# First full version of the fused cross-attention and mixture-of-experts block, written with hand-placed semaphores on five engines

A Trainium2 kernel in raw Bass, reviewed for correctness before it was run.

## The reference

~~~python
import numpy as np
import jax
import jax.numpy as jnp
def _softmax(x, axis=-1):
    return jax.nn.softmax(x, axis=axis)
def _gelu(x):
    return jax.nn.gelu(x, approximate=True)
def _silu(x):
    return jax.nn.silu(x)
def _sigmoid(x):
    return jax.nn.sigmoid(x)
def _layernorm(x, axis=-1, eps=1e-05):
    m = jnp.mean(x, axis=axis, keepdims=True)
    v = jnp.var(x, axis=axis, keepdims=True)
    return (x - m) / jnp.sqrt(v + eps)
def _scatter_add(tgt, idx, src, axis=0):
    return tgt.at[idx].add(src)
def _segment_sum(src, seg, n):
    return jax.ops.segment_sum(src, seg, n)
kernel_name = 'mk_xattn_ffn_d1_seqx_r4_d457e2'
def setup_inputs(seed: int=0):
    np.random.seed(seed)
    _w = jnp.asarray
    def _rec_inputs():
        import jax
        import jax.numpy as jnp
        _rk = jax.random.key(seed)
        x = 7.22e-05 + 1 * jax.random.normal(jax.random.fold_in(_rk, 1), (4, 512, 512), jnp.float32)
        _lenS = 512 - jax.random.randint(jax.random.fold_in(_rk, 7), (4,), 0, max(1, 512 // 4) + 1, jnp.int32)
        _lenS2 = 512 - jax.random.randint(jax.random.fold_in(_rk, 8), (4,), 0, max(1, 512 // 4) + 1, jnp.int32)
        _ctx_1024P = jax.random.normal(jax.random.fold_in(_rk, 11), (4, 16, 256), jnp.float32)
        _ctx_1024c = jax.random.dirichlet(jax.random.fold_in(_rk, 511), 0.3 * jnp.ones((16,), jnp.float32), (4, 512))
        _ctx_1024t = jnp.einsum('bsk,bkd->bsd', _ctx_1024c, _ctx_1024P)
        _ctx_1024t = _ctx_1024t * jax.lax.rsqrt(jnp.mean(jnp.square(_ctx_1024t)) + 1e-12) * 0.953939
        ctx_1024 = 2.81802e-05 + 1.00001 * (_ctx_1024t + 0.3 * jax.random.normal(jax.random.fold_in(_rk, 611), (4, 512, 256), jnp.float32))
        return (x, ctx_1024)
    x, ctx_1024 = _rec_inputs()
    def _L0_xattn_setup():
        import jax, jax.numpy as jnp
        import numpy as np
        key = jax.random.key(seed)
        ks = jax.random.split(key, 6)
        B, L, N, C, D = (8, 128, 512, 256, 128)
        return {'teacher_logits': jax.random.normal(ks[0], (B, L, N), dtype=jnp.float32), 'teacher_features': jax.random.normal(ks[1], (B, N, C), dtype=jnp.float32), 'Wq': jax.random.normal(ks[2], (D, C), dtype=jnp.float32) * (1.0 / np.sqrt(C)), 'bq': jnp.zeros((D,), dtype=jnp.float32), 'Wk': jax.random.normal(ks[3], (D, C), dtype=jnp.float32) * (1.0 / np.sqrt(C)), 'bk': jnp.zeros((D,), dtype=jnp.float32)}
    _L0_xattn_all = _L0_xattn_setup()
    _L0_xattn_in = {k: v for k, v in _L0_xattn_all.items() if k in ('Wq', 'bq', 'Wk', 'bk')}
    del _L0_xattn_all
    def _L0_ffn_setup():
        import jax, jax.numpy as jnp
        import numpy as np
        B, S, H = (2, 256, 512)
        E, K = (8, 2)
        I = 352
        IS = 1408
        WSCALE = 0.02
        key = jax.random.key(seed)
        ks = jax.random.split(key, 9)
        f32 = jnp.float32
        return {'hidden_states': jax.random.normal(ks[0], (B, S, H), dtype=f32), 'gate_w': jax.random.normal(ks[1], (E, H), dtype=f32) * WSCALE, 'w_gate': jax.random.normal(ks[2], (E, H, I), dtype=f32) * WSCALE, 'w_up': jax.random.normal(ks[3], (E, H, I), dtype=f32) * WSCALE, 'w_down': jax.random.normal(ks[4], (E, I, H), dtype=f32) * WSCALE, 'sw_gate': jax.random.normal(ks[5], (H, IS), dtype=f32) * WSCALE, 'sw_up': jax.random.normal(ks[6], (H, IS), dtype=f32) * WSCALE, 'sw_down': jax.random.normal(ks[7], (IS, H), dtype=f32) * WSCALE, 'shared_gate_w': jax.random.normal(ks[8], (H, 1), dtype=f32) * WSCALE}
    _L0_ffn_all = _L0_ffn_setup()
    _L0_ffn_in = {k: v for k, v in _L0_ffn_all.items() if k in ('gate_w', 'w_gate', 'w_up', 'w_down', 'sw_gate', 'sw_up', 'sw_down', 'shared_gate_w')}
    del _L0_ffn_all
    return {'x': x, 'ctx_1024': ctx_1024, 'L0_xattn_Wq': _L0_xattn_in['Wq'], 'L0_xattn_bq': _L0_xattn_in['bq'], 'L0_xattn_Wk': _L0_xattn_in['Wk'], 'L0_xattn_bk': _L0_xattn_in['bk'], 'L0_ffn_gate_w': _L0_ffn_in['gate_w'], 'L0_ffn_w_gate': _L0_ffn_in['w_gate'], 'L0_ffn_w_up': _L0_ffn_in['w_up'], 'L0_ffn_w_down': _L0_ffn_in['w_down'], 'L0_ffn_sw_gate': _L0_ffn_in['sw_gate'], 'L0_ffn_sw_up': _L0_ffn_in['sw_up'], 'L0_ffn_sw_down': _L0_ffn_in['sw_down'], 'L0_ffn_shared_gate_w': _L0_ffn_in['shared_gate_w']}
def reference(x, ctx_1024, L0_xattn_Wq, L0_xattn_bq, L0_xattn_Wk, L0_xattn_bk, L0_ffn_gate_w, L0_ffn_w_gate, L0_ffn_w_up, L0_ffn_w_down, L0_ffn_sw_gate, L0_ffn_sw_up, L0_ffn_sw_down, L0_ffn_shared_gate_w):
    import jax
    import jax.numpy as jnp
    def _L0_xattn_ref(teacher_logits, teacher_features, Wq, bq, Wk, bk):
        import jax, jax.numpy as jnp
        import numpy as np
        query = jnp.einsum('bnc,dc->bnd', teacher_features, Wq) + bq
        key = jnp.einsum('bnc,dc->bnd', teacher_features, Wk) + bk
        energy = jnp.einsum('bnd,bmd->bnm', query, key)
        attention = jax.nn.softmax(energy, axis=-1)
        x_m = jnp.einsum('bln,bmn->blm', teacher_logits, attention)
        return x_m
    def _L0_ffn_ref(hidden_states, gate_w, w_gate, w_up, w_down, sw_gate, sw_up, sw_down, shared_gate_w):
        import jax, jax.numpy as jnp
        import numpy as np
        B, S, H = (2, 256, 512)
        E, K = (8, 2)
        I = 352
        IS = 1408
        WSCALE = 0.02
        x = hidden_states
        logits = jnp.einsum('bsh,eh->bse', x, gate_w)
        probs = jax.nn.softmax(logits, axis=-1)
        top_w, top_i = jax.lax.top_k(probs, K)
        top_w = top_w / jnp.sum(top_w, axis=-1, keepdims=True)
        onehot = jax.nn.one_hot(top_i, E, dtype=x.dtype)
        combine = jnp.einsum('bsk,bske->bse', top_w, onehot)
        g = jnp.einsum('bsh,ehi->besi', x, w_gate)
        u = jnp.einsum('bsh,ehi->besi', x, w_up)
        h = jax.nn.silu(g) * u
        expert_out = jnp.einsum('besi,eih->besh', h, w_down)
        moe_out = jnp.einsum('besh,bse->bsh', expert_out, combine)
        sh = jax.nn.silu(x @ sw_gate) * (x @ sw_up)
        shared_out = sh @ sw_down
        shared_gate = jax.nn.sigmoid(x @ shared_gate_w)
        return moe_out + shared_out * shared_gate
    x = x + _L0_xattn_ref(_layernorm(x, axis=-1), ctx_1024, L0_xattn_Wq, L0_xattn_bq, L0_xattn_Wk, L0_xattn_bk)
    x = x + _L0_ffn_ref(_layernorm(x, axis=-1), L0_ffn_gate_w, L0_ffn_w_gate, L0_ffn_w_up, L0_ffn_w_down, L0_ffn_sw_gate, L0_ffn_sw_up, L0_ffn_sw_down, L0_ffn_shared_gate_w)
    return x
_drawn_inputs = setup_inputs
def setup_inputs(seed=0):
    import zlib
    import numpy as np
    out = dict(_drawn_inputs(seed))
    spreads = {'L0_xattn_bq': (0.0, 0.1), 'L0_xattn_bk': (0.0, 0.8)}
    factors = {'L0_ffn_gate_w': 2.869, 'L0_ffn_shared_gate_w': 7.884}
    for name, (base, spread) in spreads.items():
        noise = np.random.default_rng([zlib.crc32(name.encode()), seed]).standard_normal(out[name].shape)
        drawn = base * np.exp(spread * noise) if base else spread * noise
        out[name] = jnp.asarray(drawn.astype(out[name].dtype))
    for name, factor in factors.items():
        out[name] = (out[name] * factor).astype(out[name].dtype)
    return out
~~~

## The kernel

A first version; none has passed the check yet.

The kernel computes layer norm, cross-attention mixing, a second layer norm, top-2 expert routing and a gated shared expert in one launch, keeping all rows resident in SBUF. Large matmuls use high/low fp16 or bf16 splits, so that three fast passes stand in for an fp32 product. Batches are software-pipelined: attention for batch b+1 overlaps the second norm and routing of batch b. Expert and shared weights stream through a two-slot staging buffer, and the idle vector engine primes the counters so that the loops need no special first trip.

~~~python
from contextlib import ExitStack
import concourse.bass as bass
from concourse import mybir
ALU = mybir.AluOpType
ACT = mybir.ActivationFunctionType
AX = mybir.AxisListType
F32 = mybir.dt.float32
F16 = mybir.dt.float16
BF16 = mybir.dt.bfloat16
P = 128
HI, LO = 0, 1
PAIRS = ((HI, HI), (HI, LO), (LO, HI))
TOP_K = 2
ROUTE_STEPS = 11
GATE, UP, DOWN = 0, 1, 2
def build_xattn_moe(nc, x, ctx_in, w_q, b_q, w_k, b_k, gate_w, w_gate, w_up, w_down,
                    sw_gate, sw_up, sw_down, shared_gate_w, out, combine_dram):
    B, S, H = x.shape
    C = ctx_in.shape[2]
    E, _, I = w_gate.shape
    IS = sw_gate.shape[1]
    D = w_q.shape[0]
    RT = S // P
    KC = H // P
    CC = C // P
    EG = IS // I
    NG = E // EG + 1
    UT = IS // P
    NL = E + 1
    NC = NG * EG
    assert D == P and S == H and EG * I == IS and UT * P == IS and E % EG == 0
    EPS = 1e-5
    ATT_SCALE = 1024.0
    TURNS = CC + 2 * KC
    pieces = []
    for j in range(UT):
        cut, at = [], j * P
        while at < (j + 1) * P:
            e = at // I
            end = min((e + 1) * I, (j + 1) * P)
            cut.append((at - j * P, end - j * P, e))
            at = end
        pieces.append(cut)
    def legal(p0, p1):
        while p0 < p1:
            most = {0: 128, 32: 32, 64: 64, 96: 32}[p0]
            yield p0, min(p1, p0 + most)
            p0 = min(p1, p0 + most)
    with ExitStack() as stack:
        def sb(name, shape, dt):
            return stack.enter_context(nc.sbuf_tensor(name, shape, dt))
        def sem(name):
            return stack.enter_context(nc.semaphore(name))
        bank = [stack.enter_context(nc.psum_tensor(f"bank{i}", [P, 512], F32)) for i in range(8)]
        turn_ps = bank[0:2]
        q_ps, k_ps = bank[2], bank[3]
        energy_ps = bank[4:6]
        mix_ps = bank[6:8]
        gate_ps = [bank[0], bank[2]]
        up_ps = [bank[1], bank[3]]
        out_ps = bank[4:8]
        rows = sb("rows", [P, B * RT * H], F32)
        hT = sb("hT", [P, 2, KC, B * S], F16)
        weights = sb("weights", [P, UT, 2, 3, 512], BF16)
        staging = sb("staging", [P, 2, 3, 512], F32)
        ctx_sb = sb("ctx_sb", [P, RT, C], F32)
        normed = sb("normed", [P, RT, H], F32)
        xnT = sb("xnT", [P, 2, KC, S], F16)
        expo = sb("expo", [P, RT, S], F32)
        combineT = sb("combineT", [NC, B * S], F32)
        attn_space = sb("attn_space", [P, 2 * RT * S], F16)
        attn = attn_space[:, :].rearrange("p (a t n) -> p a t n", a=2, t=RT)
        front = attn_space[:, :].bitcast(F32)
        ctxT = front[:, 0:CC * S].rearrange("p (c n) -> p c n", c=CC)
        qT = front[:, CC * S:CC * S + S]
        kT = front[:, CC * S + S:CC * S + 2 * S]
        combine_b = expo
        silu_sb, prod = normed[:, 0:2, :], normed[:, 2:4, :]
        hidden = xnT[:, :, :, :].rearrange("p a c n -> p (a c n)")[:, 0:6 * S].bitcast(BF16).rearrange(
            "p (r a n) -> p r a n", r=3, a=2)
        wqk = sb("wqk", [P, 2, C], F32)
        wqkT = sb("wqkT", [P, 2, CC, P], F32)
        bqk = sb("bqk", [P, 2], F32)
        gw_rows = sb("gw_rows", [NL, H], F32)
        gw_rest = sb("gw_rest", [P, 2, KC, NL], F32)
        gw3 = sb("gw3", [P, KC, 3, NL], BF16)
        ident = sb("ident", [P, P], F32)
        before = sb("before", [P, E, E], F32)
        minus_half = sb("minus_half", [P, RT], F32)
        stats = sb("stats", [P, 2, RT, 6], F32)
        mean_var = sb("mean_var", [P, 2, RT, 2], F32)
        var_eps = sb("var_eps", [P, 2, RT], F32)
        rstd = sb("rstd", [P, 2, RT], F32)
        neg_max = sb("neg_max", [P, RT], F32)
        exp_sum = sb("exp_sum", [P, RT], F32)
        sum_scaled = sb("sum_scaled", [P, RT], F32)
        inv_sum = sb("inv_sum", [P, RT], F32)
        logits = sb("logits", [P, RT, NL], F32)
        top = sb("top", [P, RT], F32)
        exp_in = sb("exp_in", [P, RT, NL], F32)
        exp_out = sb("exp_out", [P, RT, NL], F32)
        soft_sum = sb("soft_sum", [P, RT], F32)
        soft_inv = sb("soft_inv", [P, RT], F32)
        probs = sb("probs", [P, RT, E], F32)
        compared = wqk[:, :, :].rearrange("p a (t e j) -> p a t e j", t=RT, e=E)
        greater, equal = compared[:, 0], compared[:, 1]
        rank = sb("rank", [P, RT, E], F32)
        top_sum = sb("top_sum", [P, RT], F32)
        top_inv = sb("top_inv", [P, RT], F32)
        gate_den = sb("gate_den", [P, RT], F32)
        gate_val = sb("gate_val", [P, RT], F32)
        combine = sb("combine", [P, RT, NC], F32)
        prime = sb("prime", [P, 1], F32)
        x0_loaded, x_rest_loaded = sem("x0_loaded"), sem("x_rest_loaded")
        ctx_loaded = sem("ctx_loaded")
        wqk_loaded, gw_loaded = sem("wqk_loaded"), sem("gw_loaded")
        staged = [sem("staged0"), sem("staged1")]
        combine_stored = [sem(f"combine_stored{b}") for b in range(B)]
        combine_loaded, out_stored = sem("combine_loaded"), sem("out_stored")
        consts_zeroed, consts_ready = sem("consts_zeroed"), sem("consts_ready")
        wqk_turned, wqkT_ready = sem("wqk_turned"), sem("wqkT_ready")
        gw_turned, gw_step = sem("gw_turned"), sem("gw_step")
        stats_done, aggr_done = [sem("stats_done1"), sem("stats_done2")], [sem("aggr_done1"), sem("aggr_done2")]
        var_ready, rstd_ready = [sem("var_ready1"), sem("var_ready2")], [sem("rstd_ready1"), sem("rstd_ready2")]
        normed_ready = [sem("normed_ready1"), sem("normed_ready2")]
        turned = sem("turned")
        ctxT_ready, qk_done, qk_ready = sem("ctxT_ready"), sem("qk_done"), sem("qk_ready")
        xhi_ready, xlo_ready = sem("xhi_ready"), sem("xlo_ready")
        energy_done, max_ready, exp_done = sem("energy_done"), sem("max_ready"), sem("exp_done")
        sum_ready, inv_ready = sem("sum_ready"), sem("inv_ready")
        ahi_ready, alo_ready = sem("ahi_ready"), sem("alo_ready")
        mix_done, added = sem("mix_done"), sem("added")
        hhi_ready, hlo_ready = sem("hhi_ready"), sem("hlo_ready")
        logits_done, logits_read = sem("logits_done"), sem("logits_read")
        r_step, exp_in_ready, r_exp = sem("r_step"), sem("exp_in_ready"), sem("r_exp")
        combine_ready, combine_turned, combineT_ready = sem("combine_ready"), sem("combine_turned"), sem("combineT_ready")
        high_split, split = sem("high_split"), sem("split")
        gate_done, up_done, down_done = sem("gate_done"), sem("up_done"), sem("down_done")
        silu_ready, prod_ready = sem("silu_ready"), sem("prod_ready")
        scaled, hid_hi, hid_lo = sem("scaled"), sem("hid_hi"), sem("hid_lo")
        block_summed = sem("block_summed")
        PRIME_ADDED, PRIME_HLO, PRIME_READ, PRIME = 2, 1, 1, 1
        def row_tile(b, i):
            return rows[:, bass.ds((b * RT + i) * H, H)]
        def first_turn(b):
            return 0 if isinstance(b, int) and b == 0 else b * TURNS - KC
        def h_turn(b, last):
            return b * TURNS + CC + KC if last else b * TURNS + 2 * (CC + KC)
        block = stack.enter_context(nc.Block())
        @block.sync
        def _(sp):
            rows_t = rows[:, :].rearrange("p (t h) -> p t h", h=H)
            def load_rows(b0, b1, x_sem):
                sp.dma_start(rows_t[:, b0 * RT:b1 * RT, :],
                             x[b0:b1].rearrange("b (t p) h -> p (b t) h", p=P)).then_inc(x_sem, 16)
            load_rows(0, 1, x0_loaded)
            sp.dma_start(wqk[:, 0, :], w_q).then_inc(wqk_loaded, 16)
            sp.dma_start(wqk[:, 1, :], w_k).then_inc(wqk_loaded, 16)
            sp.dma_start(bqk[:, 0:1], b_q.rearrange("(p a) -> p a", a=1)).then_inc(wqk_loaded, 16)
            sp.dma_start(bqk[:, 1:2], b_k.rearrange("(p a) -> p a", a=1)).then_inc(wqk_loaded, 16)
            sp.dma_start(gw_rows[0:E, :], gate_w).then_inc(gw_loaded, 16)
            sp.dma_start(gw_rows[E:NL, :], shared_gate_w.rearrange("h a -> a h")).then_inc(gw_loaded, 16)
            load_rows(1, B, x_rest_loaded)
            def load_unit_tile(g, j):
                n = g * UT + j
                if n >= 2:
                    sp.wait_ge(split, n - 1)
                slot = n % 2
                if g < NG - 1:
                    for kind, w in ((GATE, w_gate), (UP, w_up)):
                        dst = staging[:, slot, kind, :].rearrange("p (k u) -> p k u", k=KC)
                        for p0, p1, e in pieces[j]:
                            u0 = j * P + p0 - e * I
                            src = w[g * EG + e, :, u0:u0 + p1 - p0].rearrange("(k p) u -> p k u", p=P)
                            sp.dma_start(dst[:, :, p0:p1], src).then_inc(staged[slot], 16)
                    src = w_down.rearrange("e i h -> (e i) h")[(g * UT + j) * P:(g * UT + j + 1) * P, :]
                else:
                    for kind, w in ((GATE, sw_gate), (UP, sw_up)):
                        sp.dma_start(staging[:, slot, kind, :].rearrange("p (k u) -> p k u", k=KC),
                                     w[:, j * P:(j + 1) * P].rearrange("(k p) u -> p k u", p=P)
                                     ).then_inc(staged[slot], 16)
                    src = sw_down[j * P:(j + 1) * P, :]
                sp.dma_start(staging[:, slot, DOWN, :], src).then_inc(staged[slot], 16)
            def load_group(g):
                for j in range(UT):
                    load_unit_tile(g, j)
            load_group(0)
            for b in range(B):
                sp.wait_ge(combineT_ready, PRIME_READ + b + 1)
                sp.dma_start(combine_dram[:, b * S:(b + 1) * S],
                             combineT[:, b * S:(b + 1) * S]).then_inc(combine_stored[b], 16)
            for g in range(NG):
                for t in range(B):
                    n = g * B + t
                    if g == 0:
                        sp.wait_ge(combine_stored[t], 16)
                    if n == 0:
                        sp.wait_ge(alo_ready, RT * B)
                    else:
                        sp.wait_ge(scaled, UT * n)
                    src = combine_dram[g * EG:(g + 1) * EG, t * S:(t + 1) * S]
                    sp.dma_start(combine_b[:, :, :], src.partition_broadcast(P)).then_inc(combine_loaded, 16)
                if g < NG - 1:
                    load_group(g + 1)
            for t in range(B):
                sp.wait_ge(block_summed, PRIME + B * (NG - 1) + t + 1)
                sp.dma_start(out[t].rearrange("(t p) h -> p t h", p=P),
                             rows_t[:, t * RT:(t + 1) * RT, :]).then_inc(out_stored, 16)
            sp.wait_ge(out_stored, 16 * B)
        @block.gpsimd
        def _(pool):
            nc.gpsimd.memset(ident[:, :], 0.0).then_inc(consts_zeroed, 1)
            nc.gpsimd.memset(before[:, :, :], 1.0).then_inc(consts_zeroed, 1)
            nc.gpsimd.memset(minus_half[:, :], -0.5).then_inc(consts_ready, 1)
            pool.wait_ge(consts_zeroed, 2)
            nc.gpsimd.affine_select(out=ident[:, :], in_=ident[:, :], compare_op=ALU.not_equal, fill=1.0,
                                    base=0, pattern=[[-1, P]], channel_multiplier=1).then_inc(consts_ready, 1)
            nc.gpsimd.affine_select(out=before[:, :, :], in_=before[:, :, :], compare_op=ALU.is_gt, fill=0.0,
                                    base=0, pattern=[[1, E], [-1, E]], channel_multiplier=0).then_inc(consts_ready, 1)
            arrived = [0, 0]
            def split_unit_tile(g, j):
                slot = (g * UT + j) % 2
                n_dmas = 3 if g == NG - 1 else 1 + 2 * len(pieces[j])
                arrived[slot] += 16 * n_dmas
                pool.wait_ge(staged[slot], arrived[slot])
                if g > 0:
                    pool.wait_ge(down_done, PRIME + UT * (B * g - 1) + j + 1)
                nc.gpsimd.tensor_copy(weights[:, j, HI, :, :], staging[:, slot, :, :]).then_inc(high_split, 1)
                pool.wait_ge(high_split, g * UT + j + 1)
                nc.gpsimd.tensor_tensor(weights[:, j, LO, :, :], staging[:, slot, :, :], weights[:, j, HI, :, :],
                                        ALU.subtract).then_inc(split, 1)
            def inverse_deviation(which, b):
                pool.wait_ge(var_ready[which], b + 1)
                nc.gpsimd.tensor_tensor(rstd[:, which, :], var_eps[:, which, :], minus_half[:, :],
                                        ALU.pow).then_inc(rstd_ready[which], 1)
            pool.wait_ge(consts_ready, 3)
            inverse_deviation(0, 0)
            j = 0
            for b in range(B):
                if b + 1 < B:
                    inverse_deviation(0, b + 1)
                inverse_deviation(1, b)
                for _ in range(3):
                    if j < UT:
                        split_unit_tile(0, j)
                        j += 1
            for g in range(1, NG):
                for j in range(UT):
                    split_unit_tile(g, j)
        @block.scalar
        def _(act):
            def load_context(b):
                src = ctx_in[0] if isinstance(b, int) else ctx_in[bass.ds(b, 1)].rearrange("b s c -> (b s) c")
                act.dma_start(ctx_sb[:, :, :], src.rearrange("(t p) c -> p t c", p=P)).then_inc(ctx_loaded, 16)
            def context_turned(b):
                for c in range(CC):
                    act.wait_ge(turned, first_turn(b) + c + 1)
                    nc.scalar.copy(ctxT[:, c, :], turn_ps[c % 2][:, :]).then_inc(ctxT_ready, 1)
            def project(b):
                for i, ps in enumerate((q_ps, k_ps)):
                    act.wait_ge(qk_done, 2 * b + i + 1)
                    nc.scalar.activation((qT, kT)[i], ps[:, :], ACT.Identity,
                                         bias=bqk[:, i:i + 1]).then_inc(qk_ready, 1)
            def x_high(b):
                for c in range(KC):
                    act.wait_ge(turned, first_turn(b) + CC + c + 1)
                    nc.scalar.copy(xnT[:, HI, c, :], turn_ps[c % 2][:, :]).then_inc(xhi_ready, 1)
            def exponentials(b, first):
                for n in range(RT):
                    act.wait_ge(max_ready, RT * b + n + 1)
                    if not first:
                        act.wait_ge(alo_ready, RT * b - RT + n + 1)
                    nc.scalar.activation(expo[:, n, :], energy_ps[n % 2][:, :], ACT.Exp,
                                         bias=neg_max[:, n:n + 1],
                                         accum_out=exp_sum[:, n:n + 1]).then_inc(exp_done, 1)
            def h_high(b, last):
                for c in range(KC):
                    act.wait_ge(turned, h_turn(b, last) + c + 1)
                    nc.scalar.copy(hT[:, HI, c, bass.ds(b * S, S)], turn_ps[c % 2][:, :]).then_inc(hhi_ready, 1)
            def attn_high(b):
                act.wait_ge(inv_ready, b + 1)
                for n in range(RT):
                    nc.scalar.activation(attn[:, HI, n, :], expo[:, n, :], ACT.Copy,
                                         scale=inv_sum[:, n:n + 1]).then_inc(ahi_ready, 1)
            def router_exp(b):
                act.wait_ge(exp_in_ready, b + 1)
                nc.scalar.activation(exp_out[:, :, :], exp_in[:, :, :], ACT.Exp).then_inc(r_exp, 1)
            load_context(0)
            act.wait_ge(wqk_turned, 1)
            nc.scalar.copy(wqkT[:, :, :, :].rearrange("p a c d -> p (a c d)"),
                           q_ps[:, :]).then_inc(wqkT_ready, 1)
            act.wait_ge(wqk_loaded, 64)
            context_turned(0)
            project(0)
            x_high(0)
            exponentials(0, True)
            attn_high(0)
            with act.Fori(0, B - 1) as b:
                load_context(b + 1)
                context_turned(b + 1)
                project(b + 1)
                x_high(b + 1)
                exponentials(b + 1, False)
                h_high(b, False)
                attn_high(b + 1)
                router_exp(b)
            h_high(B - 1, True)
            router_exp(B - 1)
            with act.Fori(0, NG * B) as n:
                for j in range(UT):
                    act.wait_ge(gate_done, n * UT + j + 1)
                    act.wait_ge(prod_ready, n * UT + PRIME + max(0, j - 1))
                    nc.scalar.activation(silu_sb[:, j % 2, :], gate_ps[j % 2][:, :],
                                         ACT.Silu).then_inc(silu_ready, 1)
                    act.wait_ge(scaled, n * UT + j + 1)
                    act.wait_ge(down_done, n * UT + PRIME + max(0, j - 2))
                    nc.scalar.copy(hidden[:, j % 3, HI, :], prod[:, j % 2, :]).then_inc(hid_hi, 1)
        @block.vector
        def _(dve):
            def statistics(which, b):
                for i in range(RT):
                    op = nc.vector.bn_stats(stats[:, which, i, :], row_tile(b, i))
                op.then_inc(stats_done[which], 1)
                dve.wait_ge(stats_done[which], b + 1)
                for i in range(RT):
                    op = nc.vector.bn_aggr(mean_var[:, which, i, :], stats[:, which, i, :])
                op.then_inc(aggr_done[which], 1)
                dve.wait_ge(aggr_done[which], b + 1)
                nc.vector.tensor_scalar(var_eps[:, which, :], mean_var[:, which, :, 1], EPS, None,
                                        ALU.add).then_inc(var_ready[which], 1)
            def normalize(which, b):
                dve.wait_ge(rstd_ready[which], b + 1)
                for i in range(RT):
                    op = nc.vector.tensor_scalar(normed[:, i, :], row_tile(b, i), mean_var[:, which, i, 0:1],
                                                 rstd[:, which, i:i + 1], ALU.subtract, ALU.mult)
                op.then_inc(normed_ready[which], 1)
            def x_low(b):
                for c in range(KC):
                    dve.wait_ge(xhi_ready, KC * b + c + 1)
                    nc.vector.tensor_tensor(xnT[:, LO, c, :], turn_ps[c % 2][:, :], xnT[:, HI, c, :],
                                            ALU.subtract).then_inc(xlo_ready, 1)
            def row_max(b):
                for n in range(RT):
                    dve.wait_ge(energy_done, RT * b + n + 1)
                    nc.vector.tensor_reduce(neg_max[:, n:n + 1], energy_ps[n % 2][:, :], AX.X, ALU.max,
                                            negate=True).then_inc(max_ready, 1)
            def inverse_sums(b):
                dve.wait_ge(exp_done, RT * b + RT)
                nc.vector.tensor_scalar(sum_scaled[:, :], exp_sum[:, :], 1.0 / ATT_SCALE, None,
                                        ALU.mult).then_inc(sum_ready, 1)
                dve.wait_ge(sum_ready, b + 1)
                nc.vector.reciprocal(inv_sum[:, :], sum_scaled[:, :]).then_inc(inv_ready, 1)
            def attn_low(b):
                for n in range(RT):
                    dve.wait_ge(ahi_ready, RT * b + n + 1)
                    nc.vector.scalar_tensor_tensor(out=attn[:, LO, n, :], in0=expo[:, n, :],
                                                   scalar=inv_sum[:, n:n + 1], in1=attn[:, HI, n, :],
                                                   op0=ALU.mult, op1=ALU.subtract).then_inc(alo_ready, 1)
            def add_mix(b):
                for i in range(RT):
                    dve.wait_ge(mix_done, RT * b + i + 1)
                    nc.vector.scalar_tensor_tensor(out=row_tile(b, i), in0=mix_ps[i % 2][:, :],
                                                   scalar=1.0 / ATT_SCALE, in1=row_tile(b, i),
                                                   op0=ALU.mult, op1=ALU.add).then_inc(added, 1)
            def h_low(b):
                for c in range(KC):
                    dve.wait_ge(hhi_ready, KC * b + c + 1)
                    cols = bass.ds(b * S, S)
                    nc.vector.tensor_tensor(hT[:, LO, c, cols], turn_ps[c % 2][:, :], hT[:, HI, c, cols],
                                            ALU.subtract).then_inc(hlo_ready, 1)
            def route(b):
                taken = [0]
                def step(op):
                    taken[0] += 1
                    op.then_inc(r_step, 1)
                    dve.wait_ge(r_step, ROUTE_STEPS * b + taken[0])
                def over_tile(a):
                    return a[:, :].unsqueeze(2).broadcast_to([P, RT, E])
                dve.wait_ge(logits_done, b + 1)
                parts = q_ps[:, 0:RT * 3 * NL].rearrange("p (t a e) -> p t e a", t=RT, a=3)
                nc.vector.tensor_reduce(logits[:, :, :], parts, AX.X, ALU.add).then_inc(logits_read, 1)
                dve.wait_ge(logits_read, PRIME_READ + b + 1)
                step(nc.vector.tensor_reduce(top[:, :], logits[:, :, 0:E], AX.X, ALU.max))
                nc.vector.tensor_scalar(exp_in[:, :, E], logits[:, :, E], -1.0, None, ALU.mult)
                nc.vector.tensor_tensor(exp_in[:, :, 0:E], logits[:, :, 0:E], over_tile(top),
                                        ALU.subtract).then_inc(exp_in_ready, 1)
                dve.wait_ge(r_exp, b + 1)
                nc.vector.tensor_scalar(gate_den[:, :], exp_out[:, :, E], 1.0, None, ALU.add)
                step(nc.vector.tensor_reduce(soft_sum[:, :], exp_out[:, :, 0:E], AX.X, ALU.add))
                nc.vector.reciprocal(gate_val[:, :], gate_den[:, :])
                step(nc.vector.reciprocal(soft_inv[:, :], soft_sum[:, :]))
                nc.vector.tensor_copy(combine[:, :, E:NC],
                                      gate_val[:, :].unsqueeze(2).broadcast_to([P, RT, NC - E]))
                step(nc.vector.tensor_tensor(probs[:, :, :], exp_out[:, :, 0:E], over_tile(soft_inv), ALU.mult))
                for i in range(RT):
                    p_other = probs[:, i, :].unsqueeze(1).broadcast_to([P, E, E])
                    p_own = probs[:, i, :].unsqueeze(2).broadcast_to([P, E, E])
                    nc.vector.tensor_tensor(greater[:, i, :, :], p_other, p_own, ALU.is_gt)
                    op = nc.vector.tensor_tensor(equal[:, i, :, :], p_other, p_own, ALU.is_equal)
                step(op)
                step(nc.vector.tensor_tensor(equal.rearrange("p t e j -> p t (e j)"),
                                             equal.rearrange("p t e j -> p t (e j)"),
                                             before[:, :, :].rearrange("p e j -> p (e j)").unsqueeze(1)
                                             .broadcast_to([P, RT, E * E]), ALU.mult))
                step(nc.vector.tensor_tensor(greater.rearrange("p t e j -> p (t e j)"),
                                             greater.rearrange("p t e j -> p (t e j)"),
                                             equal.rearrange("p t e j -> p (t e j)"), ALU.add))
                step(nc.vector.tensor_reduce(rank[:, :, :], greater, AX.X, ALU.add))
                step(nc.vector.scalar_tensor_tensor(out=rank[:, :, :], in0=rank[:, :, :], scalar=TOP_K - 0.5,
                                                    in1=probs[:, :, :], op0=ALU.is_lt, op1=ALU.mult))
                step(nc.vector.tensor_reduce(top_sum[:, :], rank[:, :, :], AX.X, ALU.add))
                step(nc.vector.reciprocal(top_inv[:, :], top_sum[:, :]))
                nc.vector.tensor_tensor(combine[:, :, 0:E], rank[:, :, :], over_tile(top_inv),
                                        ALU.mult).then_inc(combine_ready, 1)
                assert taken[0] == ROUTE_STEPS
                dve.wait_ge(combine_turned, b + 1)
                nc.vector.tensor_copy(combineT[:, bass.ds(b * S, S)], k_ps[0:NC, :]).then_inc(combineT_ready, 1)
            nc.vector.memset(prime[:, :], 0.0).then_inc(added, PRIME_ADDED)
            nc.vector.memset(prime[:, :], 0.0).then_inc(hlo_ready, PRIME_HLO)
            nc.vector.memset(prime[:, :], 0.0).then_inc(logits_read, PRIME_READ)
            nc.vector.memset(prime[:, :], 0.0).then_inc(combineT_ready, PRIME_READ)
            nc.vector.memset(prime[:, :], 0.0).then_inc(silu_ready, PRIME)
            nc.vector.memset(prime[:, :], 0.0).then_inc(prod_ready, PRIME)
            nc.vector.memset(prime[:, :], 0.0).then_inc(down_done, PRIME)
            nc.vector.memset(prime[:, :], 0.0).then_inc(block_summed, PRIME)
            dve.wait_ge(x0_loaded, 16)
            statistics(0, 0)
            normalize(0, 0)
            gw_ps = k_ps[:, 0:KC * NL].rearrange("p (k e) -> p k e", k=KC)
            dve.wait_ge(gw_turned, 1)
            nc.vector.tensor_copy(gw3[:, :, 0, :], gw_ps).then_inc(gw_step, 1)
            dve.wait_ge(gw_step, 1)
            nc.vector.tensor_tensor(gw_rest[:, 0, :, :], gw_ps, gw3[:, :, 0, :], ALU.subtract).then_inc(gw_step, 1)
            dve.wait_ge(gw_step, 2)
            nc.vector.tensor_copy(gw3[:, :, 1, :], gw_rest[:, 0, :, :]).then_inc(gw_step, 1)
            dve.wait_ge(gw_step, 3)
            nc.vector.tensor_tensor(gw_rest[:, 1, :, :], gw_rest[:, 0, :, :], gw3[:, :, 1, :],
                                    ALU.subtract).then_inc(gw_step, 1)
            dve.wait_ge(gw_step, 4)
            nc.vector.tensor_copy(gw3[:, :, 2, :], gw_rest[:, 1, :, :]).then_inc(gw_step, 1)
            x_low(0)
            row_max(0)
            inverse_sums(0)
            attn_low(0)
            dve.wait_ge(x_rest_loaded, 16)
            dve.wait_ge(consts_ready, 3)
            with dve.Fori(0, B - 1) as b:
                statistics(0, b + 1)
                normalize(0, b + 1)
                add_mix(b)
                statistics(1, b)
                x_low(b + 1)
                normalize(1, b)
                row_max(b + 1)
                h_low(b)
                inverse_sums(b + 1)
                attn_low(b + 1)
                route(b)
            add_mix(B - 1)
            statistics(1, B - 1)
            normalize(1, B - 1)
            h_low(B - 1)
            route(B - 1)
            with dve.Fori(0, NG) as g:
                with dve.Fori(0, B) as t:
                    n = g * B + t
                    for j in range(UT):
                        dve.wait_ge(up_done, n * UT + j + 1)
                        dve.wait_ge(silu_ready, n * UT + PRIME + j + 1)
                        nc.vector.tensor_tensor(prod[:, j % 2, :], silu_sb[:, j % 2, :], up_ps[j % 2][:, :],
                                                ALU.mult).then_inc(prod_ready, 1)
                        dve.wait_ge(prod_ready, n * UT + PRIME + j + 1)
                        if j == 0:
                            dve.wait_ge(combine_loaded, n * 16 + 16)
                        for p0, p1, e in pieces[j]:
                            for a, z in legal(p0, p1):
                                op = nc.vector.tensor_tensor(prod[a:z, j % 2, :], prod[a:z, j % 2, :],
                                                             combine_b[a:z, e, :], ALU.mult)
                        op.then_inc(scaled, 1)
                        dve.wait_ge(hid_hi, n * UT + j + 1)
                        nc.vector.tensor_tensor(hidden[:, j % 3, LO, :], prod[:, j % 2, :], hidden[:, j % 3, HI, :],
                                                ALU.subtract).then_inc(hid_lo, 1)
                    dve.wait_ge(down_done, n * UT + PRIME + UT)
                    for i in range(RT):
                        op = nc.vector.tensor_tensor(row_tile(t, i), out_ps[i][:, :], row_tile(t, i), ALU.add)
                    op.then_inc(block_summed, 1)
        @block.tensor
        def _(pe):
            def turn_context(b):
                pe.wait_ge(ctx_loaded, 16 * b + 16)
                for c in range(CC):
                    for i in range(RT):
                        op = nc.tensor.transpose(turn_ps[c % 2][:, i * P:(i + 1) * P],
                                                 ctx_sb[:, i, c * P:(c + 1) * P], ident[:, :])
                    op.then_inc(turned, 1)
            def project(b):
                for i, ps in enumerate((q_ps, k_ps)):
                    for c in range(CC):
                        if i == 0:
                            pe.wait_ge(ctxT_ready, CC * b + c + 1)
                        op = nc.tensor.matmul(ps[:, :], wqkT[:, i, c, :], ctxT[:, c, :],
                                              start=(c == 0), stop=(c == CC - 1))
                    op.then_inc(qk_done, 1)
            def turn_x(b):
                pe.wait_ge(normed_ready[0], b + 1)
                for c in range(KC):
                    if c >= 2:
                        pe.wait_ge(xlo_ready, KC * b + c - 1)
                    for i in range(RT):
                        op = nc.tensor.transpose(turn_ps[c % 2][:, i * P:(i + 1) * P],
                                                 normed[:, i, c * P:(c + 1) * P], ident[:, :])
                    op.then_inc(turned, 1)
            def energies(b, first):
                pe.wait_ge(qk_ready, 2 * b + 2)
                for n in range(RT):
                    if not (first and n < 2):
                        pe.wait_ge(exp_done, RT * b + n - 1)
                    nc.tensor.matmul(energy_ps[n % 2][:, :], qT[:, n * P:(n + 1) * P], kT,
                                     start=True, stop=True).then_inc(energy_done, 1)
            def mix(b):
                pe.wait_ge(xlo_ready, KC * b + KC)
                pe.wait_ge(alo_ready, RT * b + RT)
                for i in range(RT):
                    pe.wait_ge(added, RT * b + PRIME_ADDED + i - 1)
                    for c in range(KC):
                        for s, (xp, ap) in enumerate(PAIRS):
                            op = nc.tensor.matmul(mix_ps[i % 2][:, :], xnT[:, xp, c, i * P:(i + 1) * P],
                                                  attn[:, ap, c, :], start=(c == 0 and s == 0),
                                                  stop=(c == KC - 1 and s == len(PAIRS) - 1))
                    op.then_inc(mix_done, 1)
            def turn_h(b, last):
                pe.wait_ge(normed_ready[1], b + 1)
                for c in range(KC):
                    if c >= 2 or last:
                        pe.wait_ge(hlo_ready, KC * b + PRIME_HLO + c - 1)
                    else:
                        pe.wait_ge(xlo_ready, KC * b + KC + c + 3)
                    for i in range(RT):
                        op = nc.tensor.transpose(turn_ps[c % 2][:, i * P:(i + 1) * P],
                                                 normed[:, i, c * P:(c + 1) * P], ident[:, :])
                    op.then_inc(turned, 1)
            def route(b):
                pe.wait_ge(hlo_ready, KC * b + PRIME_HLO + KC)
                pe.wait_ge(logits_read, b + PRIME_READ)
                for i in range(RT):
                    for c in range(KC):
                        for part in (HI, LO):
                            op = nc.tensor.matmul(q_ps[:, i * 3 * NL:(i + 1) * 3 * NL],
                                                  hT[:, part, c, bass.ds(b * S + i * P, P)],
                                                  gw3[:, c, :, :].rearrange("p a e -> p (a e)"),
                                                  start=(c == 0 and part == HI), stop=(c == KC - 1 and part == LO))
                op.then_inc(logits_done, 1)
                pe.wait_ge(combine_ready, b + 1)
                for i in range(RT):
                    op = nc.tensor.transpose(k_ps[0:NC, i * P:(i + 1) * P], combine[:, i, :], ident[:, :])
                op.then_inc(combine_turned, 1)
            pe.wait_ge(consts_ready, 3)
            pe.wait_ge(wqk_loaded, 64)
            for i in range(2):
                for c in range(CC):
                    op = nc.tensor.transpose(q_ps[:, (i * CC + c) * P:(i * CC + c + 1) * P],
                                             wqk[:, i, c * P:(c + 1) * P], ident[:, :])
            op.then_inc(wqk_turned, 1)
            pe.wait_ge(gw_loaded, 32)
            for c in range(KC):
                op = nc.tensor.transpose(k_ps[:, c * NL:(c + 1) * NL], gw_rows[:, c * P:(c + 1) * P],
                                         ident[0:NL, 0:NL])
            op.then_inc(gw_turned, 1)
            turn_context(0)
            pe.wait_ge(wqkT_ready, 1)
            pe.wait_ge(gw_step, 5)
            project(0)
            turn_x(0)
            energies(0, True)
            with pe.Fori(0, B - 1) as b:
                mix(b)
                turn_context(b + 1)
                pe.wait_ge(logits_read, b + PRIME_READ)
                pe.wait_ge(combineT_ready, b + PRIME_READ)
                project(b + 1)
                turn_x(b + 1)
                energies(b + 1, False)
                turn_h(b, False)
                route(b)
            mix(B - 1)
            turn_h(B - 1, True)
            route(B - 1)
            pe.wait_ge(combineT_ready, B + PRIME_READ)
            with pe.Fori(0, NG) as g:
                with pe.Fori(0, B) as t:
                    n = g * B + t
                    def gate_and_up(j):
                        pe.wait_ge(split, g * UT + j + 1)
                        for kind, banks, done, free in ((GATE, gate_ps, gate_done, silu_ready),
                                                        (UP, up_ps, up_done, prod_ready)):
                            pe.wait_ge(free, n * UT + PRIME + max(0, j - 1))
                            for c in range(KC):
                                for s, (wp, hp) in enumerate(PAIRS):
                                    op = nc.tensor.matmul(banks[j % 2][:, :],
                                                          weights[:, j, wp, kind, c * P:(c + 1) * P],
                                                          hT[:, hp, c, bass.ds(t * S, S)],
                                                          start=(c == 0 and s == 0),
                                                          stop=(c == KC - 1 and s == len(PAIRS) - 1))
                            op.then_inc(done, 1)
                    def down(j):
                        pe.wait_ge(hid_lo, n * UT + j + 1)
                        if j == 0:
                            pe.wait_ge(block_summed, n + PRIME)
                        for i in range(RT):
                            for s, (hp, wp) in enumerate(PAIRS):
                                op = nc.tensor.matmul(out_ps[i][:, :], hidden[:, j % 3, hp, i * P:(i + 1) * P],
                                                      weights[:, j, wp, DOWN, :], start=(j == 0 and s == 0),
                                                      stop=(j == UT - 1 and s == len(PAIRS) - 1))
                        op.then_inc(down_done, 1)
                    for j in range(UT + 2):
                        if j < UT:
                            gate_and_up(j)
                        if j >= 2:
                            down(j - 2)
_INS = ["x", "ctx_1024", "L0_xattn_Wq", "L0_xattn_bq", "L0_xattn_Wk", "L0_xattn_bk", "L0_ffn_gate_w",
        "L0_ffn_w_gate", "L0_ffn_w_up", "L0_ffn_w_down", "L0_ffn_sw_gate", "L0_ffn_sw_up", "L0_ffn_sw_down",
        "L0_ffn_shared_gate_w"]
def kernel(**inputs):
    import numpy as np
    import concourse.bacc as bacc
    from concourse.bass_utils import run_bass_kernel_spmd
    nc = bacc.Bacc("TRN2", target_bir_lowering=False, num_devices=1)
    arrays, args = {}, []
    for name in _INS:
        a = np.ascontiguousarray(inputs[name])
        arrays[name] = a
        args.append(nc.dram_tensor(name, a.shape, mybir.dt.from_np(a.dtype), kind="ExternalInput").ap())
    shape = inputs["x"].shape
    out = nc.dram_tensor("out", shape, F32, kind="ExternalOutput").ap()
    combine_dram = nc.dram_tensor("combine_dram", (12, shape[0] * shape[1]), F32, kind="Internal").ap()
    build_xattn_moe(nc, *args, out, combine_dram)
    r = run_bass_kernel_spmd(nc, [arrays], core_ids=[0])
    return r.results[0]["out"]
~~~

## The check

The check is the build for the chip, then a run in the instruction-level simulator with its race detector on. The run must end, and the outputs must be finite and agree with the reference within bounds. The ways it can end:

A. it passes
B. a data race: two accesses to the same memory (SBUF, PSUM or DRAM) that nothing orders, a PSUM bank conflict among them
C. a semaphore race: a wait that different increments can meet, or an increment or clear that is not ordered with a wait and can change what the wait sees
D. deadlock or hang: instructions wait on each other for ever, whether the build finds the cycle, the simulator stops, or the run times out
E. NaN or inf turns up in an output or on the way
F. wrong values: finite, but they differ from the reference by more than the check allows
G. a read of memory that was never written or still holds another tile's data, or an access out of bounds
H. the build refuses the kernel: no space, an operand or instruction that the hardware rules do not allow, or a check of the builder such as low-precision accumulation
I. the chip stops the program with an error

## The review, before the run

Sizes: B=4, RT=KC=4, CC=2, EG=4, NG=3, UT=11, NL=9, NC=12, TURNS=10.

**Space.** SBUF adds up to about 199 KB per partition, under the roughly 208 KiB usable. Eight PSUM banks and about 65 semaphores fit.

**Turn counter.** PE emits 6 turns before the loop and 10 per trip. `first_turn(b+1)` = 10b+6 and `h_turn(b, False)` = 10b+12 match, and the last is 36. Safe.

**Turn banks.** PE rewrites a bank only after `xlo_ready` or `hlo_ready`, or for the first two chunks of `turn_x` `ctxT_ready`, covers the reader two chunks back. `turn_h` waits for 4b+7 and 4b+8, which are x_low chunks 2 and 3. Safe.

**Aliases.**
- `attn` lies over `ctxT`, `qT` and `kT`. `qk_done` and `energy_done` precede its writes. The next `ctxT` write waits for a turn that PE issues after `mix(b)`.
- `expo` becomes `combine_b` after `alo_ready` 16, then after `scaled` 11n.
- `hidden` over `xnT`, silu/prod over `normed`, and `compared` over `wqk` are all ordered through PE.

**FFN counters.** Silu, prod, scaled, hid and down waits were traced for j=0, 1, 2, 10 and across blocks. The three-slot `hidden` waits for down j-3. Pool's split of group 1 waits for block 3's `down_done`, and SP's `load_group(1)` needs nothing from block 4. No cycle found. `silu_ready` and `down_done` are incremented from two engines, but the prime precedes the others through gate and hid_lo.

**Staging.** Tiles 2, 5 and 8 have two pieces, and Pool's totals match the DMA counts. A slot is refilled only after its split.

**Routing.** Eleven steps are counted and each dependent operation waits. Ties use `before`, so rank < 1.5 selects two. Safe.

**Same-engine dependencies.** The vector engine waits on its own semaphores nearly everywhere: `stats_done` before `bn_aggr`, `aggr_done`, `sum_ready`, `gw_step`, `r_step`, `prod_ready`. The Trainium skill's VectorE page says the drain does not make a same-engine read after write safe.

One hand-over has no wait. `add_mix(b)` writes `row_tile(b, i)` with `.then_inc(added, 1)`. The next call is `statistics(1, b)`, whose first instructions are `nc.vector.bn_stats(stats[:, which, i, :], row_tile(b, i))`.

- Row tiles 0 and 1 are covered indirectly. PE's mix 2 waits for `added` 4b+3 and mix 3 for 4b+4, and the vector engine then waits for those `mix_done` values.
- Tiles 2 and 3 would need `added` at 4b+5 and 4b+6. No wait with those values stands before their `bn_stats`.
- Several instructions intervene, so silicon would probably read fresh data. The same spacing separates `bn_stats` from `bn_aggr`, however, and there the code does wait. A detector that orders only by semaphores would report tiles 2 and 3 in trip 0.

The eight unsynchronised memsets of `prime` are a milder same-engine write-after-write question.

**Values.** The reference contracts `'bln,bmn->blm'`, where attention's first index is the query and its last the key, so the sum runs over keys. The kernel computes `matmul(energy_ps, qT chunk, kT)`, giving queries on partitions and keys on the free axis. `mix` then contracts the partition axis of `attn[:, ap, c, :]`, which is the query. It produces xn @ A where the reference has xn @ Aᵀ. Wq and Wk differ, so A is not symmetric and the error is of order one. If the run reaches the comparison, it should fail there.

**Build doubts.** fp16 × bf16 matmuls, `then_inc(added, 2)` on a compute instruction and Pool `pow` look acceptable but are unproven by the text.

**NaN.** The attention and expert exponents have the maximum subtracted and their sums are at least 1. No read of unwritten memory was found.

The least trusted place is the hand-over of `rows` from `add_mix` to `statistics(1, …)`. It comes ahead of the transposed mix only because a detected race stops the check before outputs are compared.

A 1%, B 51%, C 2%, D 3%, E 1%, F 34%, G 1%, H 6%, I 1%

Forecast: B

## The result

The version failed with a data race.

~~~text
RaceCondition: Single-core race (core 0)
WRITE(prime) without proper synchronization with prior op WRITE(prime) which is DVE instruction #1, but this WRITE is only synchronized with DVE instructions through #0.
Prior Instruction I-699 : DVE Memset out=[dt.float32@prime_set:[[1, 128], [1, 1]]] mode=Const constant=0  update:S[added]+=2
Current Instruction I-700 : DVE Memset out=[dt.float32@prime_set:[[1, 128], [1, 1]]] mode=Const constant=0  update:S[hlo_ready]++1
~~~

## The repair

A later version passed the same check. Against the failing version:

~~~diff
--- before.py
+++ after.py
@@ -31,7 +31,7 @@
     assert D == P and S == H and EG * I == IS and UT * P == IS and E % EG == 0
     EPS = 1e-5
     ATT_SCALE = 1024.0
-    TURNS = CC + 2 * KC
+    TURNS = CC + 3 * KC
     pieces = []
     for j in range(UT):
         cut, at = [], j * P
@@ -69,7 +69,7 @@
         expo = sb("expo", [P, RT, S], F32)
         combineT = sb("combineT", [NC, B * S], F32)
         attn_space = sb("attn_space", [P, 2 * RT * S], F16)
-        attn = attn_space[:, :].rearrange("p (a t n) -> p a t n", a=2, t=RT)
+        attnT = attn_space[:, :].rearrange("p (a t n) -> p a t n", a=2, t=RT)
         front = attn_space[:, :].bitcast(F32)
         ctxT = front[:, 0:CC * S].rearrange("p (c n) -> p c n", c=CC)
         qT = front[:, CC * S:CC * S + S]
@@ -110,7 +110,7 @@
         gate_den = sb("gate_den", [P, RT], F32)
         gate_val = sb("gate_val", [P, RT], F32)
         combine = sb("combine", [P, RT, NC], F32)
-        prime = sb("prime", [P, 1], F32)
+        carrier = sb("carrier", [P, 2], F32)
         x0_loaded, x_rest_loaded = sem("x0_loaded"), sem("x_rest_loaded")
         ctx_loaded = sem("ctx_loaded")
         wqk_loaded, gw_loaded = sem("wqk_loaded"), sem("gw_loaded")
@@ -128,6 +128,7 @@
         xhi_ready, xlo_ready = sem("xhi_ready"), sem("xlo_ready")
         energy_done, max_ready, exp_done = sem("energy_done"), sem("max_ready"), sem("exp_done")
         sum_ready, inv_ready = sem("sum_ready"), sem("inv_ready")
+        attn_ready = sem("attn_ready")
         ahi_ready, alo_ready = sem("ahi_ready"), sem("alo_ready")
         mix_done, added = sem("mix_done"), sem("added")
         hhi_ready, hlo_ready = sem("hhi_ready"), sem("hlo_ready")
@@ -145,7 +146,9 @@
         def first_turn(b):
             return 0 if isinstance(b, int) and b == 0 else b * TURNS - KC
         def h_turn(b, last):
-            return b * TURNS + CC + KC if last else b * TURNS + 2 * (CC + KC)
+            return b * TURNS + CC + 2 * KC if last else b * TURNS + 2 * CC + 3 * KC
+        def attn_turn(b):
+            return b * TURNS + CC + KC
         block = stack.enter_context(nc.Block())
         @block.sync
         def _(sp):
@@ -269,7 +272,7 @@
                 for n in range(RT):
                     act.wait_ge(max_ready, RT * b + n + 1)
                     if not first:
-                        act.wait_ge(alo_ready, RT * b - RT + n + 1)
+                        act.wait_ge(alo_ready, RT * b)
                     nc.scalar.activation(expo[:, n, :], energy_ps[n % 2][:, :], ACT.Exp,
                                          bias=neg_max[:, n:n + 1],
                                          accum_out=exp_sum[:, n:n + 1]).then_inc(exp_done, 1)
@@ -278,10 +281,9 @@
                     act.wait_ge(turned, h_turn(b, last) + c + 1)
                     nc.scalar.copy(hT[:, HI, c, bass.ds(b * S, S)], turn_ps[c % 2][:, :]).then_inc(hhi_ready, 1)
             def attn_high(b):
-                act.wait_ge(inv_ready, b + 1)
-                for n in range(RT):
-                    nc.scalar.activation(attn[:, HI, n, :], expo[:, n, :], ACT.Copy,
-                                         scale=inv_sum[:, n:n + 1]).then_inc(ahi_ready, 1)
+                for c in range(KC):
+                    act.wait_ge(turned, attn_turn(b) + c + 1)
+                    nc.scalar.copy(attnT[:, HI, c, :], turn_ps[c % 2][:, :]).then_inc(ahi_ready, 1)
             def router_exp(b):
                 act.wait_ge(exp_in_ready, b + 1)
                 nc.scalar.activation(exp_out[:, :, :], exp_in[:, :, :], ACT.Exp).then_inc(r_exp, 1)
@@ -318,10 +320,14 @@
         @block.vector
         def _(dve):
             def statistics(which, b):
+                if which == 1:
+                    dve.wait_ge(added, RT * b + PRIME_ADDED + RT)
+                    nc.vector.memset(carrier[:, 1:2], 0.0)
                 for i in range(RT):
                     op = nc.vector.bn_stats(stats[:, which, i, :], row_tile(b, i))
                 op.then_inc(stats_done[which], 1)
                 dve.wait_ge(stats_done[which], b + 1)
+                nc.vector.memset(carrier[:, 0:1], 0.0)
                 for i in range(RT):
                     op = nc.vector.bn_aggr(mean_var[:, which, i, :], stats[:, which, i, :])
                 op.then_inc(aggr_done[which], 1)
@@ -350,12 +356,16 @@
                                         ALU.mult).then_inc(sum_ready, 1)
                 dve.wait_ge(sum_ready, b + 1)
                 nc.vector.reciprocal(inv_sum[:, :], sum_scaled[:, :]).then_inc(inv_ready, 1)
+            def scale_attn(b):
+                dve.wait_ge(inv_ready, b + 1)
+                for n in range(RT):
+                    op = nc.vector.tensor_scalar(expo[:, n, :], expo[:, n, :], inv_sum[:, n:n + 1], None, ALU.mult)
+                op.then_inc(attn_ready, 1)
             def attn_low(b):
-                for n in range(RT):
-                    dve.wait_ge(ahi_ready, RT * b + n + 1)
-                    nc.vector.scalar_tensor_tensor(out=attn[:, LO, n, :], in0=expo[:, n, :],
-                                                   scalar=inv_sum[:, n:n + 1], in1=attn[:, HI, n, :],
-                                                   op0=ALU.mult, op1=ALU.subtract).then_inc(alo_ready, 1)
+                for c in range(KC):
+                    dve.wait_ge(ahi_ready, KC * b + c + 1)
+                    nc.vector.tensor_tensor(attnT[:, LO, c, :], turn_ps[c % 2][:, :], attnT[:, HI, c, :],
+                                            ALU.subtract).then_inc(alo_ready, 1)
             def add_mix(b):
                 for i in range(RT):
                     dve.wait_ge(mix_done, RT * b + i + 1)
@@ -415,14 +425,14 @@
                 assert taken[0] == ROUTE_STEPS
                 dve.wait_ge(combine_turned, b + 1)
                 nc.vector.tensor_copy(combineT[:, bass.ds(b * S, S)], k_ps[0:NC, :]).then_inc(combineT_ready, 1)
-            nc.vector.memset(prime[:, :], 0.0).then_inc(added, PRIME_ADDED)
-            nc.vector.memset(prime[:, :], 0.0).then_inc(hlo_ready, PRIME_HLO)
-            nc.vector.memset(prime[:, :], 0.0).then_inc(logits_read, PRIME_READ)
-            nc.vector.memset(prime[:, :], 0.0).then_inc(combineT_ready, PRIME_READ)
-            nc.vector.memset(prime[:, :], 0.0).then_inc(silu_ready, PRIME)
-            nc.vector.memset(prime[:, :], 0.0).then_inc(prod_ready, PRIME)
-            nc.vector.memset(prime[:, :], 0.0).then_inc(down_done, PRIME)
-            nc.vector.memset(prime[:, :], 0.0).then_inc(block_summed, PRIME)
+            dve.sem_inc(added, PRIME_ADDED)
+            dve.sem_inc(hlo_ready, PRIME_HLO)
+            dve.sem_inc(logits_read, PRIME_READ)
+            dve.sem_inc(combineT_ready, PRIME_READ)
+            dve.sem_inc(silu_ready, PRIME)
+            dve.sem_inc(prod_ready, PRIME)
+            dve.sem_inc(down_done, PRIME)
+            dve.sem_inc(block_summed, PRIME)
             dve.wait_ge(x0_loaded, 16)
             statistics(0, 0)
             normalize(0, 0)
@@ -441,6 +451,7 @@
             x_low(0)
             row_max(0)
             inverse_sums(0)
+            scale_attn(0)
             attn_low(0)
             dve.wait_ge(x_rest_loaded, 16)
             dve.wait_ge(consts_ready, 3)
@@ -454,6 +465,7 @@
                 row_max(b + 1)
                 h_low(b)
                 inverse_sums(b + 1)
+                scale_attn(b + 1)
                 attn_low(b + 1)
                 route(b)
             add_mix(B - 1)
@@ -517,6 +529,17 @@
                         pe.wait_ge(exp_done, RT * b + n - 1)
                     nc.tensor.matmul(energy_ps[n % 2][:, :], qT[:, n * P:(n + 1) * P], kT,
                                      start=True, stop=True).then_inc(energy_done, 1)
+            def turn_attn(b, first):
+                pe.wait_ge(attn_ready, b + 1)
+                for c in range(KC):
+                    if c >= 2:
+                        pe.wait_ge(alo_ready, KC * b + c - 1)
+                    elif first:
+                        pe.wait_ge(xlo_ready, KC)
+                    for m in range(RT):
+                        op = nc.tensor.transpose(turn_ps[c % 2][:, m * P:(m + 1) * P],
+                                                 expo[:, m, c * P:(c + 1) * P], ident[:, :])
+                    op.then_inc(turned, 1)
             def mix(b):
                 pe.wait_ge(xlo_ready, KC * b + KC)
                 pe.wait_ge(alo_ready, RT * b + RT)
@@ -525,21 +548,21 @@
                     for c in range(KC):
                         for s, (xp, ap) in enumerate(PAIRS):
                             op = nc.tensor.matmul(mix_ps[i % 2][:, :], xnT[:, xp, c, i * P:(i + 1) * P],
-                                                  attn[:, ap, c, :], start=(c == 0 and s == 0),
+                                                  attnT[:, ap, c, :], start=(c == 0 and s == 0),
                                                   stop=(c == KC - 1 and s == len(PAIRS) - 1))
                     op.then_inc(mix_done, 1)
             def turn_h(b, last):
                 pe.wait_ge(normed_ready[1], b + 1)
                 for c in range(KC):
-                    if c >= 2 or last:
+                    if c >= 2:
                         pe.wait_ge(hlo_ready, KC * b + PRIME_HLO + c - 1)
-                    else:
+                    elif not last:
                         pe.wait_ge(xlo_ready, KC * b + KC + c + 3)
                     for i in range(RT):
                         op = nc.tensor.transpose(turn_ps[c % 2][:, i * P:(i + 1) * P],
                                                  normed[:, i, c * P:(c + 1) * P], ident[:, :])
                     op.then_inc(turned, 1)
-            def route(b):
+            def router_logits(b):
                 pe.wait_ge(hlo_ready, KC * b + PRIME_HLO + KC)
                 pe.wait_ge(logits_read, b + PRIME_READ)
                 for i in range(RT):
@@ -550,6 +573,7 @@
                                                   gw3[:, c, :, :].rearrange("p a e -> p (a e)"),
                                                   start=(c == 0 and part == HI), stop=(c == KC - 1 and part == LO))
                 op.then_inc(logits_done, 1)
+            def turn_combine(b):
                 pe.wait_ge(combine_ready, b + 1)
                 for i in range(RT):
                     op = nc.tensor.transpose(k_ps[0:NC, i * P:(i + 1) * P], combine[:, i, :], ident[:, :])
@@ -572,6 +596,7 @@
             project(0)
             turn_x(0)
             energies(0, True)
+            turn_attn(0, True)
             with pe.Fori(0, B - 1) as b:
                 mix(b)
                 turn_context(b + 1)
@@ -581,10 +606,13 @@
                 turn_x(b + 1)
                 energies(b + 1, False)
                 turn_h(b, False)
-                route(b)
+                router_logits(b)
+                turn_attn(b + 1, False)
+                turn_combine(b)
             mix(B - 1)
             turn_h(B - 1, True)
-            route(B - 1)
+            router_logits(B - 1)
+            turn_combine(B - 1)
             pe.wait_ge(combineT_ready, B + PRIME_READ)
             with pe.Fori(0, NG) as g:
                 with pe.Fori(0, B) as t:
~~~

## Which parts matter

Each of these was run through the same check:

- only the part of the repair at lines 131 to 272 (from `ahi_ready, alo_ready = sem("ahi_ready"), sem("alo_ready")`) of the failing version: failed with a data race, as before
- the repair without its part at lines 542 to 587 (from `def route(b):`) of the failing version: deadlocked ("DeadlockException: Deadlock detected! / simulate(): machine quiescent with 25 timeline(s) still parked — deadlock: /   core 0 I-1370: parked on SemWait { wait: SyncWait { sync_type: semaphore, id: 142, ant_name: Some("alo_ready"), wait_mode: sem_ge_reg, wait_value: None, wait_reg: Some("PE_tmp_1365") }, receive_overhead_ns: 12 }")

## Why

**The fault.** Eight lines in a row on the vector engine write the same tile, starting with:

`nc.vector.memset(prime[:, :], 0.0).then_inc(added, PRIME_ADDED)`
`nc.vector.memset(prime[:, :], 0.0).then_inc(hlo_ready, PRIME_HLO)`

The author needs only the semaphore increments. Each increment rides on a memset of `prime`, so eight writes to one address are issued with no `dve.wait_ge` between them.

**How the message comes about.** The memsets are the first instructions of the vector block. The tool numbers the first one DVE instruction #1, with `update:S[added]+=2`. The second, with `update:S[hlo_ready]++1`, overlaps it. No wait on `added` stands between the two, so the second is "only synchronized with DVE instructions through #0". The detector took no credit from program order between these two vector instructions, and no wait had shown the earlier one complete. (On the tensor engine, the later version that passed still accumulates many matmuls into one bank with no wait between them.) The six later memsets have the same defect, but the tool stopped at the first pair.

**What removes it.** The repair replaces the eight memsets with `dve.sem_inc(added, PRIME_ADDED)` and its seven siblings, and drops `prime`. The counts are unchanged and no memory is written, so this pair cannot race. That is a cure, since the writes had no purpose.

**What the part runs show.**
- Lines 131 to 272 alone (the `attn_ready` semaphore, `h_turn` and `attn_turn` but not `TURNS`, the `alo_ready` wait in `exponentials`) still fail with the race "as before". They leave the memsets in place.
- The repair without lines 542 to 587 got past the memsets and deadlocked. In code order PE makes CC + KC = 6 turns before its loop, and without `turn_attn(0, True)` it goes straight to `mix(0)`. There it parks on `alo_ready` at 4. The vector engine in `attn_low(0)` waits for `ahi_ready`. ScalarE in `attn_high(0)` waits for `turned` at `attn_turn(0) + 0 + 1` = 7. PE's next turn is in `turn_context(1)`, behind `mix(0)`. Those lines complete the new attention transpose; they do not bear on the race.

**Other lines of the repair.** `attnT`, `turn_attn`, `scale_attn`, `attn_turn` and the new `TURNS` concern values. The failing version puts queries on the partitions of `attn` and contracts over them, while the reference `'bln,bmn->blm'` contracts over keys. By the code this is a second fault, which the race hid.

`dve.wait_ge(added, RT * b + PRIME_ADDED + RT)` in `statistics` orders `add_mix` before `bn_stats`. Without it, row tiles 2 and 3 have no wait that covers the write between the write and the read.

**Not settled.** No run has the `sem_inc` lines alone on the failing version. It is therefore not shown whether the `rows` hand-over would have been reported next or whether the values would then have failed. Nor is it shown what the two `carrier` memsets in `statistics` are needed for. One column of `prime` per memset, or a wait after each, should also satisfy this report (not run).

## On a chip

For the reported pair, only the checker objects: by the code all eight memsets store 0.0 and nothing reads `prime`, so the order of the writes cannot matter. The transposed attention hidden behind it would give wrong numbers on a chip, by the code; no run shows that.

## The review in hindsight

The letter was right, the place was not. The review saw the lines that failed and passed over them: "The eight unsynchronised memsets of `prime` are a milder same-engine write-after-write question." It had just stated the rule that decides them, that "A detector that orders only by semaphores would report" an uncovered pair. It applied that rule to row tiles 2 and 3 in trip 0 and not to these lines.

For a chip the milder rating is right, since the order of these writes cannot matter there; the review gave no reason for carrying it over to the checker. For the checker the code gave every sign of a report: same address, adjacent instructions, a different semaphore on each, no wait, and the very start of the vector block. They come before any access of `rows` by the vector engine.

The arithmetic on `added` (4b+3 and 4b+4 covered, 4b+5 and 4b+6 not) holds, and the repair adds that wait; whether the tool would have reported it is not run. The reading of the transposed mix agrees with the reference and with the repair's new transpose.

## What to carry to other kernels

Off the tensor engine, list every pair of same-engine instructions that touch the same bytes, at least one of them writing, write after write included, and find the wait or explicit drain that covers the earlier one; here the detector gave no credit for program order between two vector memsets, even of a scratch tile that nothing reads. To prime a semaphore, use an increment that writes no memory, as `dve.sem_inc` does here. When a detector rule has been worked out for one hand-over, apply it from the first instruction of each engine's block, since here the first overlap in the vector block was the one reported.
